# A change to a kernel

A Trainium2 kernel in Tile for eight cores. Each change is traced through the code before it is run; then its result is given, and at the end why.

## The inputs

From the reference program:

~~~python
kernel_name = 'mk_seq_postln_d1_jaxref_r8_859f54'
~~~

The reference program's inputs, by name, type and shape, before any split over the cores:

~~~text
L0_attn_x: bfloat16 [1, 2048, 128]
L0_attn_Wqkv: bfloat16 [1536, 128]
L0_attn_Wo: bfloat16 [128, 512]
L0_ffn_ln_g: bfloat16 [128]
L0_ffn_ln_b: bfloat16 [128]
L0_ffn_aw1: bfloat16 [128, 512]
L0_ffn_ab1: bfloat16 [512]
L0_ffn_aw2: bfloat16 [512, 128]
L0_ffn_ab2: bfloat16 [128]
L0_ffn_gate_w: bfloat16 [128, 6]
L0_ffn_gate_b: bfloat16 [6]
L0_ffn_ew1: bfloat16 [6, 128, 256]
L0_ffn_eb1: bfloat16 [6, 256]
L0_ffn_ew2: bfloat16 [6, 256, 128]
L0_ffn_eb2: bfloat16 [6, 128]
L0_ffn_gens: bfloat16 [4, 128, 128]
L0_ffn_gc_w: bfloat16 [256, 1]
L0_ffn_gc_b: bfloat16 [1]
~~~

## The kernel

This version passes the check below.

~~~python
import numpy as np
import ml_dtypes
from concourse import mybir
import concourse.bass as bass
from concourse.masks import make_identity
BF = mybir.dt.bfloat16
F32 = mybir.dt.float32
F32R = mybir.dt.float32r
I32 = mybir.dt.int32
U32 = mybir.dt.uint32
AF = mybir.ActivationFunctionType
OP = mybir.AluOpType
AX = mybir.AxisListType
ET = mybir.EngineType
T = 2048
D = 128
HD = 64
NEG = -1.0e30
EPS = 1e-5
SAFE = 70.0
LIM = 16.0 * SAFE
EPS2 = EPS * EPS / (1.0 + EPS)
KX = float(np.sqrt(128.0 / (1.0 + EPS)))
K1 = float(np.sqrt(128.0))
B_H = 0
B_AB = 2048
B_EX = 2200
B_EPS = 2976
B_G = 2980
B_W = 3008
CW = 648
def input_shard_spec():
    return {
        "L0_attn_Wqkv": (("core_a", "core_b", "hbm"), None),
        "L0_ffn_gens": (("core_a", "core_b"), None, None),
    }
def _tables():
    bf = ml_dtypes.bfloat16
    pos = np.arange(T, dtype=np.float32)[:, None]
    div = np.exp(np.arange(0, HD, 2, dtype=np.float32) * np.float32(-np.log(10000.0) / HD)).astype(np.float32)
    ang = (pos * div).astype(np.float32)
    pe = np.stack([np.sin(ang), np.cos(ang)], axis=-1).reshape(T, HD)
    pet = np.concatenate([pe.T, pe.T], axis=0)
    c = np.zeros((128, CW), np.float32)
    c[:, 0:128] = np.eye(128)
    s = np.arange(128)[:, None]
    t = np.arange(128)[None, :]
    c[:, 128:256] = np.where(t < s, 0.0, 1.0)
    c[:, 256:384] = np.eye(128) - 1.0 / 128.0
    c[:, 384:512] = np.where(t < s, NEG, 0.0)
    c[:64, 512:576] = 1.0
    c[64:, 576:640] = 1.0
    c[:, 640:648] = np.arange(8)[None, :]
    return np.concatenate([c, pet], axis=1).astype(bf)
def kernel(tc, ins, outs):
    nc = tc.nc
    P = 128
    x = ins["L0_attn_x"]
    out = outs[0]
    tab_d = nc.inline_tensor(_tables(), name="tab")
    pid = nc.sync.partition_id()
    groups = [list(range(8))]
    V = nc.vector
    stt = nc.vector.scalar_tensor_tensor
    mm = nc.tensor.matmul
    with (
        tc.sbuf_pool(name="sb", bufs=1) as sb,
        tc.sbuf_pool(name="wk", bufs=2) as wk,
        tc.sbuf_pool(name="pp", bufs=6) as ppool,
        tc.psum_pool(name="psS", bufs=2) as psS,
        tc.psum_pool(name="psO", bufs=2) as psO,
        tc.psum_pool(name="psM", bufs=2) as psM,
    ):
        with tc.manual_schedule(engines={ET.PE, ET.DVE, ET.Activation, ET.SP, ET.Pool}):
            wT = sb.tile([P, 320], BF, name="wT")
            xT = sb.tile([P, T], BF, name="xT")
            cst = sb.tile([P, CW + T], BF, name="cst")
            pet = cst[:, CW : CW + T]
            wq = sb.tile([96, 2, P], BF, name="wq")
            nc.sync.dma_start_transpose(out=xT[:, 0:512], in_=x[0, 0:512, :])
            nc.scalar.dma_start(out=wq[:], in_=ins["L0_attn_Wqkv"][:, :].rearrange("(n p) e -> p n e", p=96))
            nc.scalar.dma_start(out=pet[:, 0:512], in_=tab_d[:, CW : CW + 512])
            nc.sync.dma_start_transpose(out=xT[:, 512:1024], in_=x[0, 512:1024, :])
            nc.scalar.dma_start(out=pet[:, 512:1024], in_=tab_d[:, CW + 512 : CW + 1024])
            nc.sync.dma_start_transpose(out=xT[:, 1024:2048], in_=x[0, 1024:2048, :])
            nc.sync.dma_start(out=cst[:, 0:CW], in_=tab_d[:, 0:CW])
            nc.sync.dma_start(out=pet[:, 1024:2048], in_=tab_d[:, CW + 1024 : CW + 2048])
            nc.scalar.preload_act_table_set("exp_and_others")
            idt = sb.tile([P, P], BF, name="idt")
            make_identity(nc, idt[:])
            ident = idt[:]
            bz = sb.tile([P, B_W], BF, name="bz")
            nc.gpsimd.memset(bz[:], 0.0)
            nc.gpsimd.memset(bz[0:1, B_EPS : B_EPS + 1], float(np.sqrt(128.0 * EPS2)))
            nc.gpsimd.memset(bz[0:1, B_G : B_G + 8], NEG)
            spare = sb.tile([P, 12, 65], F32, name="spare")
            nc.gpsimd.memset(spare[:], 0.0)
            tri = cst[:, 128:256]
            cent = cst[:, 256:384]
            maskT = cst[:, 384:512]
            wz = sb.tile([P, 512], BF, name="wz")
            V.memset(wz[:], 0.0)
            selqk = sb.tile([P, P], BF, name="selqk")
            V.memset(selqk[:], 0.0)
            V.memset(selqk[0:64, 0:64], 1.0)
            V.memset(selqk[64:128, 64:128], 1.0)
            st_ = {}
            NSQ = 3
            def r32(name):
                return sb.tile([P, 256], F32R, name=name)
            gen = sb.tile([P, 256], BF, name="gen")
            nc.sync.dma_start(out=gen[:, 0:128], in_=ins["L0_ffn_gens"][0, :, :])
            nc.sync.dma_start_transpose(out=gen[:, 128:256], in_=ins["L0_ffn_gens"][0, :, :])
            B1 = r32("B1")
            nc.gpsimd.tensor_scalar(B1[:], gen[:], 1.0 / (1 << NSQ), None, OP.mult)
            idp = sb.tile([P, 256], F32, name="idp")
            nc.gpsimd.tensor_copy(idp[:, 0:128], ident)
            nc.gpsimd.tensor_copy(idp[:, 128:256], ident)
            BI = sb.tile([P, 256], F32, name="BI")
            nc.gpsimd.tensor_tensor(BI[:], B1[:], idp[:], OP.add)
            P1 = sb.tile([P, 256], F32, name="P1")
            nc.gpsimd.tensor_scalar(P1[:], B1[:], 0.25, None, OP.mult)
            nc.gpsimd.tensor_tensor(P1[:], P1[:], idp[:], OP.add)
            st_.update(B1=B1, BI=BI, P1=P1)
            a2T = sb.tile([P, 512], BF, name="a2T")
            nc.sync.dma_start_transpose(out=a2T[:], in_=ins["L0_ffn_aw2"][:, :])
            e2T = sb.tile([P, 1536], BF, name="e2T")
            e2v = ins["L0_ffn_ew2"][:, :, :].rearrange("e h d -> (e h) d")
            nc.sync.dma_start_transpose(out=e2T[:, 0:1024], in_=e2v[0:1024, :])
            nc.sync.dma_start_transpose(out=e2T[:, 1024:1536], in_=e2v[1024:1536, :])
            lsum = sb.tile([P, P], F32, name="lsum")
            V.memset(lsum[:], 0.0)
            V.memset(lsum[0:1, :], 1.0)
            V.memset(lsum[64:65, :], 1.0)
            ones = sb.tile([P, P], BF, name="ones")
            V.memset(ones[:], 1.0)
            va = sb.tile([P, 16, HD + 1], BF, name="va")
            V.memset(va[:, :, HD : HD + 1], 1.0)
            nhalf = sb.tile([P, 2], F32, name="nhalf")
            V.memset(nhalf[:], -0.5)
            sgn = sb.tile([P, 129], F32, name="sgn")
            V.memset(sgn[:, 0:128], -0.5)
            V.memset(sgn[:, 128:129], 0.5)
            u2 = [sb.tile([P, 129], F32, name=f"u2{h}") for h in range(2)]
            for h in range(2):
                nc.gpsimd.memset(u2[h][:, 128:129], float(np.sqrt(128.0 * EPS)))
            keep = sb.tile([P, 1], F32, name="keep")
            V.memset(keep[:], 1.0)
            pz = psM.tile([P, 512], F32, name="m")
            for _ in range(6):
                mm(pz[:], lhsT=wz[:, 0:128], rhs=wz[:], start=True, stop=True)
            pw = psS.tile([P, 2, 512], F32, name="s")[:, 0, :]
            for n in range(2):
                mm(pw[:, 96 * n : 96 * n + 96], lhsT=wq[:, n, :], rhs=ident[0:96, 0:96], start=True, stop=True)
            for _ in range(2):
                mm(pz[:], lhsT=wz[:, 0:128], rhs=wz[:], start=True, stop=True)
            V.tensor_copy(wT[:, 0:192], pw[:, 0:192])
            V.tensor_copy(wT[:, 192:256], wT[:, 64:128])
            V.tensor_copy(wT[:, 256:320], wT[:, 0:64])
            A = sb.tile([P, T], BF, name="A")
            B = sb.tile([P, T], BF, name="B")
            sq = sb.tile([P, T], BF, name="sq")
            nmx = sb.tile([P, 4], F32, name="nmx")
            run = sb.tile([P, 4], F32, name="run")
            sc = sb.tile([P, 3], F32, name="sc")
            flag = sb.tile([1, 1], I32, name="flag")
            pb_ = {}
            pa_ = {}
            def proj(c):
                cs = slice(512 * c, 512 * c + 512)
                a_ = psM.tile([P, 512], F32, name="m")[:]
                pa_[c] = a_
                mm(a_, lhsT=wT[:, 0:128], rhs=xT[:, cs], start=True, stop=False)
                mm(a_, lhsT=ident, rhs=pet[:, cs], start=False, stop=True)
            def projb(c):
                cs = slice(512 * c, 512 * c + 512)
                pb_[c] = psO.tile([P, 512], F32, name="o")
                mm(pb_[c][:], lhsT=wT[:, 192:320], rhs=xT[:, cs], start=True, stop=True)
            def aevac(c):
                cs = slice(512 * c, 512 * c + 512)
                if c < 2:
                    nc.scalar.activation(sq[:, cs], pa_[c], AF.Square)
                nc.scalar.activation(A[:, cs], pa_[c], AF.Identity)
            def badd(c):
                cs = slice(512 * c, 512 * c + 512)
                V.tensor_tensor(B[:, cs], pb_[c][:], pet[:, cs], OP.add)
            def swap(c):
                cs = slice(512 * c, 512 * c + 512)
                nc.sync.dma_start(out=B[0:64, cs], in_=A[64:128, cs])
                nc.sync.dma_start(out=B[64:128, cs], in_=A[0:64, cs])
            def square(c):
                cs = slice(512 * c, 512 * c + 512)
                V.tensor_tensor(sq[:, cs], A[:, cs], A[:, cs], OP.mult)
            pn_ = {}
            def bn(c):
                cs = slice(512 * c, 512 * c + 512)
                if c == 0:
                    pn = psS.tile([P, 2, 512], F32, name="s")[:, 0, :]
                else:
                    pn = psM.tile([P, 512], F32, name="m")[:]
                pn_[c] = pn
                mm(pn, lhsT=selqk[:], rhs=sq[:, cs], start=True, stop=True)
                V.tensor_reduce(nmx[:, c : c + 1], pn, AX.X, OP.max)
                if c > 0:
                    V.tensor_reduce(run[:, c : c + 1], nmx[:, 0 : c + 1], AX.X, OP.max)
            def bl(c):
                pn = pn_[c]
                src = nmx if c == 0 else run
                mm(pn[:, 0:1], lhsT=lsum[:], rhs=src[:, c : c + 1], start=True, stop=True)
                if c < 3:
                    V.tensor_scalar(sc[:, c : c + 1], pn[:, 0:1], LIM, 0.125, OP.is_le, OP.mult)
                else:
                    V.tensor_scalar(flag[:], pn[0:1, 0:1], LIM, None, OP.is_gt)
            pv_ = {}
            def v_mm(g):
                pv = psO.tile([P, 512], F32, name="o") if g == 0 else psM.tile([P, 512], F32, name="m")
                pv_[g] = pv
                for b in range(8):
                    bb = 8 * g + b
                    mm(pv[:, 64 * b : 64 * b + 64], lhsT=xT[:, 128 * bb : 128 * bb + 128], rhs=wT[:, 128:192], start=True, stop=True)
            def v_evac(g):
                src = pv_[g][:].rearrange("p (b d) -> p b d", d=64)
                dst = va[:, 8 * g : 8 * g + 8, 0:HD]
                V.tensor_copy(dst, src)
            an = [sb.tile([P, 8, HD], BF, name=f"an{h}") for h in range(2)]
            rcv = [sb.tile([P, 8, HD], BF, name=f"rcv{h}") for h in range(2)]
            def pieces_of(c):
                d = 4 * c
                r = [[(2 * p, 0, 0), (2 * p + 1, 0, 512)] for p in range(2 * c)]
                r.append([(d, 0, 0), (d + 1, 1, 512), (d + 3, 3, 896)])
                r.append([(d + 2, 2, 0)])
                return [(c, i, len(r), p) for i, p in enumerate(r)]
            po = {}
            stS = {}
            ptS = {}
            def qk(item):
                c, i, n_, piece = item
                s_ = psS.tile([P, 2, 512], F32, name="s")
                sf = s_[:].rearrange("p a b -> p (a b)")
                for (sbk, off, pos) in piece:
                    n = 512 - 128 * off
                    h = pos // 512
                    k_ = (B if h == 0 else A)[64 * h : 64 * h + 64, 128 * sbk : 128 * sbk + 128]
                    q_ = (A if h == 0 else B)[64 * h : 64 * h + 64, 512 * c + 128 * off : 512 * c + 512]
                    mm(sf[:, pos : pos + n], lhsT=k_, rhs=q_, start=(pos % 512 == 0), stop=True, skip_group_check=True)
                for (sbk, off, pos) in piece:
                    if sbk >= 4 * c:
                        mm(sf[:, pos : pos + 128], lhsT=ident, rhs=maskT, start=False, stop=True, skip_group_check=True)
                stS[(c, i)] = sf
            def ex(item):
                c, i, n_, piece = item
                tot = max(pos + 512 - 128 * off for (_, off, pos) in piece)
                pt = ppool.tile([P, 1024], BF, name="pt")
                scale = sc[:, c : c + 1] if c < 2 or (c == 2 and i < 3) else 0.125
                nc.scalar.activation(pt[:, 0:tot], stS[(c, i)][:, 0:tot], AF.Exp, scale=scale)
                ptS[(c, i)] = pt
            def pv(item):
                c, i, n_, piece = item
                if i == 0:
                    po[c] = [psO.tile([P, 512], F32, name="o") for _ in range(2)]
                pt = ptS[(c, i)]
                first = i == 0
                for (sbk, off, pos) in piece:
                    for tb in range(off, 4):
                        last = i == n_ - 1 and tb == 3
                        a = pos + 128 * (tb - off)
                        for h in range(2):
                            mm(
                                po[c][h][:, 65 * tb : 65 * tb + 65], lhsT=pt[64 * h : 64 * h + 64, a : a + 128],
                                rhs=va[64 * h : 64 * h + 64, sbk, :], start=first, stop=last, skip_group_check=True,
                            )
                        first = False
            def evac(c):
                p0, p1 = po[c]
                t1 = wk.tile([P, 260], F32, name="t1")
                if c < 1:
                    V.tensor_copy(t1[:], p1[:, 0:260])
                    V.tensor_tensor(t1[:], t1[:], p0[:, 0:260], OP.add)
                else:
                    stt(t1[:], p1[:, 0:260], keep[:], spare[:, 4 * c - 4 : 4 * c, :].rearrange("p a b -> p (a b)"), OP.mult, OP.add)
                    stt(t1[:], p0[:, 0:260], keep[:], t1[:], OP.mult, OP.add)
                tv = t1[:].rearrange("p (t d) -> p t d", d=65)
                rl = wk.tile([P, 4, 1], F32, name="rl")
                V.reciprocal(rl[:], tv[:, :, 64:65])
                V.tensor_tensor(an[c // 2][:, 4 * (c % 2) : 4 * (c % 2) + 4, :], tv[:, :, 0:64], rl[:].broadcast_to([P, 4, 64]), OP.mult)
            def exchange(h):
                with tc.collective(replica_groups=groups, shared_outs=[rcv[h][:]], sems=1) as cc:
                    (recv,) = cc.sems
                    cc.remote_dma_broadcast_einops(rcv[h][:], an[h][:], remote_sem=recv, rearrange="R p S f -> S p R f")
                    cc.wait_inc(recv, 16, acquire=[rcv[h][:]])
            lo, hi = slice(0, 128), slice(128, 256)
            def pair_mm(l0, r0, l1, r1):
                pe_ = psM.tile([P, 512], F32, name="m")
                mm(pe_[:, 0:128], lhsT=l0, rhs=r0, start=True, stop=True)
                mm(pe_[:, 128:256], lhsT=l1, rhs=r1, start=True, stop=True)
                return pe_[:, 0:256]
            def ex1():
                B1 = st_["B1"]
                B2 = r32("B2")
                V.tensor_copy(B2[:], pair_mm(B1[:, hi], B1[:, lo], B1[:, lo], B1[:, hi]))
                st_["B2"] = B2
            def ex2():
                B1, B2, BI, P1 = st_["B1"], st_["B2"], st_["BI"], st_["P1"]
                B3 = r32("B3")
                V.tensor_copy(B3[:], pair_mm(B2[:, hi], B1[:, lo], B2[:, lo], B1[:, hi]))
                Va = sb.tile([P, 256], F32, name="Va")
                stt(Va[:], B2[:], 1.0 / 20.0, P1[:], OP.mult, OP.add)
                Vt = r32("Vt")
                stt(Vt[:], B3[:], 1.0 / 120.0, Va[:], OP.mult, OP.add)
                st_.update(B3=B3, Vt=Vt)
            def ex3():
                B2, BI = st_["B2"], st_["BI"]
                W = sb.tile([P, 256], F32, name="W")
                stt(W[:], B2[:], 0.5, BI[:], OP.mult, OP.add)
                st_["W"] = W
            def ex4():
                B3, Vt, W = st_["B3"], st_["Vt"], st_["W"]
                X = r32("X0")
                stt(X[:], pair_mm(B3[:, hi], Vt[:, lo], Vt[:, lo], B3[:, hi]), 1.0 / 6.0, W[:], OP.mult, OP.add)
                st_["X"] = X
            def exsq(i):
                X = st_["X"]
                X2 = r32(f"X{i}")
                V.tensor_copy(X2[:], pair_mm(X[:, hi], X[:, lo], X[:, lo], X[:, hi]))
                st_["X"] = X2
            it = pieces_of(0) + pieces_of(1)
            it2 = pieces_of(2) + pieces_of(3)
            proj(0)
            aevac(0)
            projb(0)
            badd(0)
            proj(1)
            aevac(1)
            bn(0)
            projb(1)
            qk(it[0])
            bl(0)
            badd(1)
            proj(2)
            ex(it[0])
            aevac(2)
            swap(2)
            bn(1)
            qk(it[1])
            v_mm(0)
            ex(it[1])
            qk(it[2])
            bl(1)
            ex(it[2])
            proj(3)
            aevac(3)
            swap(3)
            square(2)
            v_evac(0)
            qk(it[3])
            ex(it[3])
            bn(2)
            pv(it[0])
            square(3)
            qk(it[4])
            ex(it[4])
            pv(it[1])
            bl(2)
            qk(it[5])
            evac(0)
            bn(3)
            ex1()
            ex(it[5])
            qk(it2[0])
            ex(it2[0])
            qk(it2[1])
            ex(it2[1])
            pv(it[2])
            pv(it[3])
            qk(it2[2])
            ex(it2[2])
            bl(3)
            pv(it[4])
            pv(it[5])
            wo = sb.tile([P, 512], BF, name="wo")
            nc.sync.dma_start(out=wo[:], in_=ins["L0_attn_Wo"][:, :])
            xTo = sb.tile([P, 2, P], BF, name="xTo")
            for h in range(2):
                nc.sync.dma_start(out=xTo[:, h, :], in_=xT[:, bass.ds(pid * 128 + h * 1024, 128)])
            rows = sb.tile([16, P], BF, name="rows")
            nc.sync.dma_start(out=rows[0:6, :], in_=ins["L0_ffn_eb2"][:, :])
            nc.sync.dma_start(out=rows[6:7, :], in_=ins["L0_ffn_ab2"][:].rearrange("(o f) -> o f", o=1))
            nc.sync.dma_start(out=rows[7:8, :], in_=ins["L0_ffn_ln_g"][:].rearrange("(o f) -> o f", o=1))
            nc.sync.dma_start(out=rows[8:9, :], in_=ins["L0_ffn_ln_b"][:].rearrange("(o f) -> o f", o=1))
            nc.sync.dma_start(out=rows[9:11, :], in_=ins["L0_ffn_gc_w"][:, :].rearrange("(o f) q -> o (f q)", o=2))
            aw1 = sb.tile([P, 512], BF, name="aw1")
            nc.sync.dma_start(out=aw1[:], in_=ins["L0_ffn_aw1"][:, :])
            ew1 = sb.tile([P, 6, 256], BF, name="ew1")
            nc.sync.dma_start(out=ew1[:], in_=ins["L0_ffn_ew1"][:, :, :].rearrange("e d h -> d e h"))
            gw = sb.tile([P, 8], BF, name="gw")
            V.memset(gw[:], 0.0)
            nc.sync.dma_start(out=gw[:, 0:6], in_=ins["L0_ffn_gate_w"][:, :])
            nc.sync.dma_start(out=bz[0:1, 0:512], in_=ins["L0_ffn_ab1"][:].rearrange("(o f) -> o f", o=1))
            nc.sync.dma_start(out=bz[0:1, 512:2048], in_=ins["L0_ffn_eb1"][:, :].rearrange("(o e) h -> o (e h)", o=1))
            nc.sync.dma_start(out=bz[0:1, B_G : B_G + 6], in_=ins["L0_ffn_gate_b"][:].rearrange("(o f) -> o f", o=1))
            gcb = sb.tile([1, 1], BF, name="gcb")
            nc.sync.dma_start(out=gcb[:], in_=ins["L0_ffn_gc_b"][:].rearrange("(o f) -> o f", o=1))
            rv = nc.values_load(flag[0:1, 0:1], engines=[ET.PE, ET.DVE, ET.Activation, ET.Pool, ET.SP])
            with tc.If(rv != 0):
                smt = sb.tile([P, T], F32, name="smt")
                nc.gpsimd.iota(smt[:], pattern=[[1, T]], base=0, channel_multiplier=-1, allow_small_or_imprecise_dtypes=True)
                res = sb.tile([P, 16, 65], F32, name="res")
                V.memset(res[:], 1.0)
                lim = sb.tile([P, 1], F32, name="lim")
                V.memset(lim[:], 0.0)
                qb = sb.tile([HD, P], BF, name="qb")
                sm = sb.tile([P, T], F32, name="sm")
                sx = sb.tile([P, T], BF, name="sx")
                pT = sb.tile([P, 16, P], BF, name="pT")
                sv = sb.tile([P, 8], F32, name="sv")
                with tc.For_i(0, 16, iteration_sync="reg_based") as b:
                    V.tensor_copy(qb[:], A[0:HD, bass.ds(b * 128, 128)])
                    V.tensor_scalar(sm[:], smt[:], lim[:], NEG, OP.is_gt, OP.mult)
                    for g in range(4):
                        sp_ = psM.tile([P, 512], F32, name="m")
                        mm(sp_[:], lhsT=qb[:], rhs=B[0:HD, 512 * g : 512 * g + 512], start=True, stop=True)
                        V.tensor_tensor(sm[:, 512 * g : 512 * g + 512], sm[:, 512 * g : 512 * g + 512], sp_[:], OP.add)
                    V.tensor_reduce(sv[:, 0:1], sm[:], AX.X, OP.max)
                    V.tensor_scalar(sv[:, 1:2], sv[:, 0:1], -0.125, None, OP.mult)
                    nc.scalar.activation(sx[:], sm[:], AF.Exp, bias=sv[:, 1:2], scale=0.125)
                    for g in range(4):
                        tp = psM.tile([P, 512], F32, name="m")
                        for j in range(4):
                            mm(tp[:, 128 * j : 128 * j + 128], lhsT=sx[:, 512 * g + 128 * j : 512 * g + 128 * j + 128], rhs=ident, start=True, stop=True)
                        V.tensor_copy(pT[:, 4 * g : 4 * g + 4, :].rearrange("p a b -> p (a b)"), tp[:])
                    ro = psM.tile([P, 512], F32, name="m")
                    for k in range(16):
                        mm(ro[:, 0:65], lhsT=pT[:, k, :], rhs=va[:, k, :], start=(k == 0), stop=(k == 15))
                    V.reciprocal(sv[:, 2:3], ro[:, 64:65])
                    V.tensor_scalar(res[:, bass.ds(b, 1), 0:64].rearrange("p o d -> p (o d)"), ro[:, 0:64], sv[:, 2:3], None, OP.mult)
                    V.tensor_scalar(lim[:], lim[:], 128.0, None, OP.add)
                V.tensor_copy(an[0][:, 0:4, :], res[:, 0:4, 0:64])
                V.tensor_copy(spare[:], res[:, 4:16, :])
                V.memset(keep[:], 0.0)
                nc.gpsimd.memset(A[0:64, 1536:2048], 0.0)
                nc.gpsimd.memset(B[64:128, 1536:2048], 0.0)
            qk(it2[3])
            ex(it2[3])
            evac(1)
            exchange(0)
            def prep_small():
                pc = psM.tile([P, 512], F32, name="m")
                mm(pc[:, 0:11], lhsT=rows[0:11, :], rhs=ident[0:11, 0:11], start=True, stop=True)
                colf = sb.tile([P, 16], F32, name="colf")
                V.tensor_copy(colf[:, 0:11], pc[:, 0:11])
                colb = sb.tile([P, 16], BF, name="colb")
                V.tensor_copy(colb[:, 0:11], pc[:, 0:11])
                gk = sb.tile([P, 1], F32, name="gk")
                V.tensor_scalar(gk[:], pc[:, 7:8], KX, None, OP.mult)
                ca = sb.tile([P, 130], BF, name="ca")
                nc.gpsimd.tensor_copy(ca[:, 0:128], cent)
                nc.gpsimd.tensor_copy(ca[:, 128:129], colb[:, 9:10])
                cb = sb.tile([P, 130], F32R, name="cb")
                nc.gpsimd.tensor_copy(cb[:, 0:128], cent)
                nc.gpsimd.tensor_copy(cb[:, 128:129], colf[:, 10:11])
                nc.gpsimd.tensor_copy(cb[:, 129:130], colf[:, 10:11])
                iota = sb.tile([P, 8], F32, name="iota")
                nc.gpsimd.tensor_copy(iota[:], cst[:, 640:648])
                st_.update(colf=colf, colb=colb, gk=gk, ca=ca, cb=cb, iota=iota)
            woT = sb.tile([P, 4, P], BF, name="woT")
            def prep_wo():
                ps = psM.tile([P, 512], F32, name="m")
                for j in range(4):
                    mm(ps[:, 128 * j : 128 * j + 128], lhsT=wo[:, 128 * j : 128 * j + 128], rhs=cent, start=True, stop=True)
                V.tensor_copy(woT[:].rearrange("p a b -> p (a b)"), ps[:])
            eall = sb.tile([P, 8, 256], BF, name="eall")
            def exlast():
                X = st_["X"]
                eb = sb.tile([P, 256], BF, name="eb")
                V.tensor_copy(eb[:], pair_mm(X[:, hi], X[:, lo], X[:, lo], X[:, hi]))
                with tc.collective(replica_groups=groups, shared_outs=[eall[:]], sems=1) as cc:
                    (recv,) = cc.sems
                    cc.remote_dma_broadcast_einops(eall[:], eb[:], remote_sem=recv, repeat="R p f -> S p R f")
                    cc.wait_inc(recv, 16, acquire=[eall[:]])
            RC = sb.tile([P, 129], BF, name="RC")
            def exR1():
                E = [eall[:, 2 * i, 0:128] for i in range(4)]
                ETr = [eall[:, 2 * i, 128:256] for i in range(4)]
                pr1 = psM.tile([P, 512], F32, name="m")
                mm(pr1[:, 0:128], lhsT=ETr[2], rhs=E[3], start=True, stop=True)
                mm(pr1[:, 128:256], lhsT=E[1], rhs=ETr[0], start=True, stop=True)
                r1 = r32("r1")
                V.tensor_copy(r1[:], pr1[:, 0:256])
                st_["r1"] = r1
            def exR2():
                r1 = st_["r1"]
                pr2 = psM.tile([P, 512], F32, name="m")
                mm(pr2[:, 0:128], lhsT=r1[:, 0:128], rhs=r1[:, 128:256], start=True, stop=True)
                RT = sb.tile([P, 128], F32R, name="RT")
                V.tensor_copy(RT[:], pr2[:, 0:128])
                st_["RT"] = RT
            def exR3():
                pr3 = psM.tile([P, 512], F32, name="m")
                mm(pr3[:, 0:130], lhsT=st_["RT"][:], rhs=st_["cb"][:], start=True, stop=True)
                V.tensor_scalar(RC[:], pr3[:, 0:129], 0.25, None, OP.mult)
            w2 = sb.tile([P, 16, 129], BF, name="w2")
            def prep_a2(g):
                ps = psM.tile([P, 512], F32, name="m")
                for j in range(2):
                    k = 2 * g + j
                    mm(ps[:, 129 * j : 129 * j + 129], lhsT=a2T[:, 128 * k : 128 * k + 128], rhs=st_["ca"][:, 0:129], start=True, stop=True)
                if g == 1:
                    mm(ps[0:1, 260:389], lhsT=st_["colb"][:, 6:7], rhs=st_["ca"][:, 0:129], start=True, stop=True)
                V.tensor_copy(w2[:, 2 * g : 2 * g + 2, :].rearrange("p a b -> p (a b)"), ps[:, 0:258])
                if g == 1:
                    V.tensor_copy(bz[0:1, B_AB : B_AB + 128], ps[0:1, 260:388])
                    V.tensor_tensor(bz[0:1, B_AB + 128 : B_AB + 129], ps[0:1, 388:389], gcb[:], OP.add)
            def prep_e2(g):
                ps = (psM if g % 2 else psO).tile([P, 512], F32, name="m" if g % 2 else "o")
                for j in range(3):
                    k = 3 * g + j
                    mm(ps[:, 129 * j : 129 * j + 129], lhsT=e2T[:, 128 * k : 128 * k + 128], rhs=RC[:], start=True, stop=True)
                dst = w2[:, 4 + 3 * g : 7 + 3 * g, :].rearrange("p a b -> p (a b)")
                if g < 2:
                    nc.scalar.activation(dst, ps[:, 0:387], AF.Identity)
                else:
                    V.tensor_copy(dst, ps[:, 0:387])
            er = sb.tile([6, 129], BF, name="er")
            sel = sb.tile([6, 6, P], BF, name="sel")
            nc.gpsimd.tensor_copy(sel[:], idt[0:6, 0:6].rearrange("p (e o) -> p e o", o=1).broadcast_to([6, 6, P]))
            def prep_eb():
                ps = psM.tile([P, 512], F32, name="m")
                mm(ps[0:6, 0:129], lhsT=st_["colb"][:, 0:6], rhs=RC[:], start=True, stop=True)
                V.tensor_copy(er[:], ps[0:6, 0:129])
            pre_ = {}
            def pre(h):
                if h == 0:
                    pa = psM.tile([P, 512], F32, name="m")[:]
                    qa = [pa[:, 0:256], pa[:, 256:512]]
                else:
                    tt_ = psS.tile([P, 2, 512], F32, name="s")
                    py = tt_[:, 1, :]
                    qa = [tt_[:, 0, 0:256], tt_[:, 1, 256:512]]
                def resid():
                    mm(py[:, 128:129], lhsT=ones[:], rhs=bz[:, B_EPS : B_EPS + 1], start=True, stop=False, skip_group_check=True)
                    mm(py[:, 0:128], lhsT=xTo[:, h, :], rhs=cent, start=False, stop=False, skip_group_check=True)
                if h == 1:
                    resid()
                rv_ = rcv[h][:].rearrange("p r f -> p (r f)")
                for j in range(4):
                    mm(qa[j // 2][:, 128 * (j % 2) : 128 * (j % 2) + 128], lhsT=rv_[:, 128 * j : 128 * j + 128], rhs=ident,
                       start=(h == 0 or j < 2), stop=True, skip_group_check=True)
                aT = wk.tile([P, 4, P], BF, name="aT")
                if h == 0:
                    V.tensor_copy(aT[:].rearrange("p a b -> p (a b)"), pa)
                else:
                    V.tensor_copy(aT[:, 0:2, :].rearrange("p a b -> p (a b)"), qa[0])
                    nc.scalar.activation(aT[:, 2:4, :].rearrange("p a b -> p (a b)"), qa[1], AF.Identity)
                yield
                if h == 0:
                    py = psM.tile([P, 512], F32, name="m")[:]
                    resid()
                for j in range(4):
                    mm(py[:, 0:128], lhsT=aT[:, j, :], rhs=woT[:, j, :], start=False, stop=(j == 3), skip_group_check=True)
                ss = wk.tile([P, 4], F32, name="ss")
                jk = wk.tile([P, 129], F32, name="jk")
                if h == 0:
                    yb = sb.tile([P, 129], F32, name="yb")
                    V.tensor_copy(yb[:], py[:, 0:129])
                    py = yb[:]
                    stt(jk[:], py, 1.0, py, OP.mult, OP.mult, accum_out=ss[:, 0:1])
                else:
                    nc.scalar.activation(jk[:], py[:, 0:129], AF.Square, accum_out=ss[:, 0:1])
                nc.gpsimd.tensor_tensor(ss[:, 1:2], ss[:, 0:1], nhalf[:, 0:1], OP.pow)
                nc.gpsimd.tensor_scalar(ss[:, 2:3], ss[:, 0:1], 128.0 * (EPS - EPS2), None, OP.add)
                nc.gpsimd.tensor_tensor(ss[:, 3:4], ss[:, 2:3], nhalf[:, 0:1], OP.pow)
                yield
                xh = wk.tile([P, P], BF, name="xh")
                V.tensor_scalar(xh[:], py[:, 0:128], ss[:, 1:2], None, OP.mult)
                yield
                px = psM.tile([P, 512], F32, name="m")[:, 0:128] if h == 0 else qa[0][:, 0:128]
                mm(px, lhsT=xh[:], rhs=ident, start=True, stop=True, skip_group_check=True)
                xnT = wk.tile([P, P], BF, name="xnT")
                V.tensor_scalar(xnT[:], px, st_["gk"][:], st_["colf"][:, 8:9], OP.mult, OP.add)
                x1 = wk.tile([P, P], F32, name="x1")
                V.tensor_scalar(x1[:], py[:, 0:128], ss[:, 3:4], 2.0 * K1, OP.mult, OP.mult)
                pre_[h] = (x1, xnT)
            ob = [sb.tile([P, P], BF, name=f"ob{h}") for h in range(2)]
            oall = [sb.tile([P, 8, P], BF, name=f"oall{h}") for h in range(2)]
            pab_ = {}
            hid_ = {}
            ph_ = {}
            def ffn_fill(h, g):
                ph = psS.tile([P, 2, 512], F32, name="s")
                for b in range(2):
                    for j in range(4):
                        k = 8 * g + 4 * b + j
                        mm(ph[:, b, 128 * j : 128 * j + 128], lhsT=bz[:, 128 * k : 128 * k + 128], rhs=ones[:], start=(j == 0), stop=False, skip_group_check=True)
                ph_[(h, g)] = ph
            def ffn_gate0(h):
                pab = psM.tile([P, 512], F32, name="m")
                pab_[h] = pab
                mm(pab[:, 0:129], lhsT=ones[:], rhs=bz[:, B_AB : B_AB + 129], start=True, stop=False, skip_group_check=True)
            pg_ = {}
            def ffn_gate1(h):
                pg = psM.tile([P, 512], F32, name="m")
                pg_[h] = pg
                mm(pg[:, 0:8], lhsT=ones[:], rhs=bz[:, B_G : B_G + 8], start=True, stop=False, skip_group_check=True)
                mm(pg[:, 0:8], lhsT=pre_[h][1][:], rhs=gw[:], start=False, stop=True, skip_group_check=True)
            def ffn_hid(h, g):
                xnT = pre_[h][1]
                if g == 0:
                    hid_[h] = wk.tile([P, 16, P], BF, name="hid")
                ph = ph_[(h, g)]
                for b in range(2):
                    for j in range(4):
                        k = 8 * g + 4 * b + j
                        if k < 4:
                            w_ = aw1[:, 128 * k : 128 * k + 128]
                        else:
                            w_ = ew1[:, (k - 4) // 2, 128 * ((k - 4) % 2) : 128 * ((k - 4) % 2) + 128]
                        mm(ph[:, b, 128 * j : 128 * j + 128], lhsT=w_, rhs=xnT[:], start=False, stop=(j == 3), skip_group_check=True)
                nc.scalar.activation(hid_[h][:, 8 * g : 8 * g + 8, :].rearrange("p a b -> p (a b)"), ph[:].rearrange("p a b -> p (a b)"), AF.Gelu)
            gt_ = {}
            def ffn_gate2(h):
                lg = wk.tile([P, 8], F32, name="lg")
                V.tensor_copy(lg[:], pg_[h][:, 0:8])
                m8 = wk.tile([P, 8], F32, name="m8")
                V.max(m8[:], lg[:])
                df = wk.tile([P, 1], F32, name="df")
                V.tensor_tensor(df[:], m8[:, 1:2], m8[:, 0:1], OP.subtract)
                ix = wk.tile([P, 8], U32, name="ix")
                V.max_index(ix[:], m8[:], lg[:])
                ixf = wk.tile([P, 2], F32, name="ixf")
                V.tensor_copy(ixf[:], ix[:, 0:2])
                tA = wk.tile([P, 8], F32, name="tA")
                V.tensor_scalar(tA[:], st_["iota"][:], ixf[:, 0:1], None, OP.is_equal)
                sA = wk.tile([P, 8], F32, name="sA")
                stt(sA[:], st_["iota"][:], ixf[:, 1:2], tA[:], OP.is_equal, OP.add)
                dA = wk.tile([P, 8], F32, name="dA")
                stt(dA[:], st_["iota"][:], ixf[:, 1:2], tA[:], OP.is_equal, OP.subtract)
                gt_[h] = (df, sA, dA)
            def ffn_gate3(h):
                df, sA, dA = gt_[h]
                th = wk.tile([P, 1], F32, name="th")
                nc.scalar.activation(th[:], df[:], AF.Tanh, scale=0.5)
                wv = wk.tile([P, 8], F32, name="wv")
                stt(wv[:], dA[:], th[:], sA[:], OP.mult, OP.add)
                gt_[h] = wv
            acc_ = {}
            ua_ = {}
            def ffn_abel(h):
                pab = pab_[h]
                for j in range(4):
                    mm(pab[:, 0:129], lhsT=hid_[h][:, j, :], rhs=w2[:, j, :], start=False, stop=(j == 3), skip_group_check=True)
                acc = wk.tile([P, 129], F32, name="acc")
                V.tensor_tensor(acc[:], pab[:, 0:129], sgn[:], OP.mult)
                ua = wk.tile([P, P], F32, name="ua")
                V.tensor_tensor(ua[:], pre_[h][0][:], pab[:, 0:128], OP.add)
                acc_[h] = acc
                ua_[h] = ua
            pex_ = {}
            def ffn_ebias(h, g):
                pe_ = psO.tile([P, 512], F32, name="o")
                pex_[(h, g)] = pe_
                for j in range(2):
                    mm(pe_[:, 129 * j : 129 * j + 129], lhsT=sel[:, 2 * g + j, :], rhs=er[:], start=(j == 0), stop=False, skip_group_check=True)
            def ffn_exp(h, g):
                pe_ = pex_[(h, g)]
                for j in range(2):
                    e = 2 * g + j
                    for k in range(2):
                        mm(pe_[:, 129 * j : 129 * j + 129], lhsT=hid_[h][:, 4 + 2 * e + k, :], rhs=w2[:, 4 + 2 * e + k, :], start=False, stop=(k == 1), skip_group_check=True)
                for j in range(2):
                    e = 2 * g + j
                    a2 = wk.tile([P, 129], F32, name="acc")
                    stt(a2[:], pe_[:, 129 * j : 129 * j + 129], gt_[h][:, e : e + 1], acc_[h][:], OP.mult, OP.add)
                    acc_[h] = a2
            def ffn_out(h):
                acc, ua = acc_[h], ua_[h]
                zt = wk.tile([P, 1], F32, name="zt")
                nc.scalar.activation(zt[:], acc[:, 128:129], AF.Tanh)
                V.tensor_tensor(ua[:], ua[:], acc[:, 0:128], OP.add)
                stt(u2[h][:, 0:128], acc[:, 0:128], zt[:], ua[:], OP.mult, OP.add)
                s2 = wk.tile([P, 2], F32, name="s2")
                jk = wk.tile([P, 129], F32, name="jk")
                stt(jk[:], u2[h][:], 1.0, u2[h][:], OP.mult, OP.mult, accum_out=s2[:, 0:1])
                nc.gpsimd.tensor_tensor(s2[:, 1:2], s2[:, 0:1], nhalf[:, 0:1], OP.pow)
                V.tensor_scalar(ob[h][:], u2[h][:, 0:128], s2[:, 1:2], K1, OP.mult, OP.mult)
            def gather(h):
                with tc.collective(replica_groups=groups, shared_outs=[oall[h][:]], sems=1) as cc:
                    (recv,) = cc.sems
                    cc.remote_dma_broadcast_einops(oall[h][:], ob[h][:], remote_sem=recv, repeat="R p f -> S p R f")
                    cc.wait_inc(recv, 16, acquire=[oall[h][:]])
                nc.sync.dma_start(out=out[0, 1024 * h : 1024 * h + 1024, :].rearrange("(r p) e -> p r e", p=P), in_=oall[h][:])
            pg0 = pre(0)
            nx = lambda g: next(g, None)
            q_ = lambda k: (qk(it2[k]), ex(it2[k]))
            v_ = lambda k: pv(it2[k])
            ex2()
            q_(4)
            v_mm(1)
            v_evac(1)
            v_(0)
            q_(5)
            v_(1)
            ex3()
            prep_wo()
            v_(2)
            q_(6)
            v_(3)
            ex4()
            q_(7)
            prep_small()
            v_(4)
            v_(5)
            q_(8)
            exsq(1)
            evac(2)
            prep_a2(0)
            q_(9)
            exsq(2)
            v_(6)
            v_(7)
            q_(10)
            nx(pg0)
            v_(8)
            q_(11)
            exlast()
            v_(9)
            q_(12)
            nx(pg0)
            v_(10)
            q_(13)
            nx(pg0)
            v_(11)
            prep_a2(1)
            ffn_fill(0, 0)
            nx(pg0)
            v_(12)
            v_(13)
            exR1()
            evac(3)
            exchange(1)
            exR2()
            exR3()
            ffn_gate1(0)
            warm = wk.tile([P, 1], F32, name="warm")
            nc.scalar.activation(warm[:], keep[:], AF.Gelu)
            ffn_hid(0, 0)
            prep_e2(2)
            prep_eb()
            prep_e2(3)
            ffn_fill(0, 1)
            ffn_hid(0, 1)
            ffn_gate2(0)
            ffn_gate3(0)
            prep_e2(0)
            prep_e2(1)
            ffn_gate0(0)
            ffn_abel(0)
            pg1 = pre(1)
            nx(pg1)
            ffn_ebias(0, 0)
            ffn_ebias(0, 1)
            nx(pg1)
            ffn_exp(0, 0)
            ffn_gate0(1)
            ffn_fill(1, 0)
            nx(pg1)
            ffn_exp(0, 1)
            nx(pg1)
            ffn_gate1(1)
            ffn_hid(1, 0)
            ffn_fill(1, 1)
            ffn_hid(1, 1)
            ffn_gate2(1)
            ffn_ebias(0, 2)
            ffn_exp(0, 2)
            ffn_gate3(1)
            ffn_out(0)
            gather(0)
            ffn_abel(1)
            ffn_ebias(1, 0)
            ffn_ebias(1, 1)
            ffn_exp(1, 0)
            ffn_exp(1, 1)
            ffn_ebias(1, 2)
            ffn_exp(1, 2)
            ffn_out(1)
            gather(1)
~~~

## The check

Each version is built for the chip and then run in the instruction-level simulator with its race detector on. The run must end, and the outputs must be finite and agree with the reference within bounds. A version can fail by a data race, a semaphore race, a deadlock, NaN or inf, wrong values, a read of memory that it has not written, or a refusal by the build. The simulator fills memory that was never written with NaN and refuses most reads of bytes that still belong to an earlier tile. Tile gives a tile its slot at its first write; tiles of one tag take their slots in the order in which the code first writes them, while other ready work may be reordered; a deadlock over slots is found when the kernel is built.

## Change 1, to the kernel above

~~~diff
--- before.py
+++ after.py
@@ -571,12 +571,18 @@
                 nc.gpsimd.tensor_tensor(ss[:, 3:4], ss[:, 2:3], nhalf[:, 0:1], OP.pow)
                 yield
                 xh = wk.tile([P, P], BF, name="xh")
-                V.tensor_scalar(xh[:], py[:, 0:128], ss[:, 1:2], None, OP.mult)
+                if h == 0:
+                    V.tensor_scalar(xh[:], py[:, 0:128], ss[:, 1:2], None, OP.mult)
+                else:
+                    nc.scalar.activation(xh[:], py[:, 0:128], AF.Identity, scale=ss[:, 1:2])
                 yield
                 px = psM.tile([P, 512], F32, name="m")[:, 0:128] if h == 0 else qa[0][:, 0:128]
                 mm(px, lhsT=xh[:], rhs=ident, start=True, stop=True, skip_group_check=True)
                 xnT = wk.tile([P, P], BF, name="xnT")
-                V.tensor_scalar(xnT[:], px, st_["gk"][:], st_["colf"][:, 8:9], OP.mult, OP.add)
+                if h == 0:
+                    V.tensor_scalar(xnT[:], px, st_["gk"][:], st_["colf"][:, 8:9], OP.mult, OP.add)
+                else:
+                    nc.scalar.activation(xnT[:], px, AF.Identity, scale=st_["gk"][:], bias=st_["colf"][:, 8:9])
                 x1 = wk.tile([P, P], F32, name="x1")
                 V.tensor_scalar(x1[:], py[:, 0:128], ss[:, 3:4], 2.0 * K1, OP.mult, OP.mult)
                 pre_[h] = (x1, xnT)
@@ -626,6 +632,7 @@
                 V.tensor_tensor(df[:], m8[:, 1:2], m8[:, 0:1], OP.subtract)
                 ix = wk.tile([P, 8], U32, name="ix")
                 V.max_index(ix[:], m8[:], lg[:])
+                yield
                 ixf = wk.tile([P, 2], F32, name="ixf")
                 V.tensor_copy(ixf[:], ix[:, 0:2])
                 tA = wk.tile([P, 8], F32, name="tA")
@@ -635,6 +642,7 @@
                 dA = wk.tile([P, 8], F32, name="dA")
                 stt(dA[:], st_["iota"][:], ixf[:, 1:2], tA[:], OP.is_equal, OP.subtract)
                 gt_[h] = (df, sA, dA)
+                yield
             def ffn_gate3(h):
                 df, sA, dA = gt_[h]
                 th = wk.tile([P, 1], F32, name="th")
@@ -648,11 +656,11 @@
                 pab = pab_[h]
                 for j in range(4):
                     mm(pab[:, 0:129], lhsT=hid_[h][:, j, :], rhs=w2[:, j, :], start=False, stop=(j == 3), skip_group_check=True)
-                acc = wk.tile([P, 129], F32, name="acc")
+                acc = wk.tile([P, 129], F32, name="acc0")
                 V.tensor_tensor(acc[:], pab[:, 0:129], sgn[:], OP.mult)
                 ua = wk.tile([P, P], F32, name="ua")
                 V.tensor_tensor(ua[:], pre_[h][0][:], pab[:, 0:128], OP.add)
-                acc_[h] = acc
+                acc_[(h, 0)] = acc
                 ua_[h] = ua
             pex_ = {}
             def ffn_ebias(h, g):
@@ -668,8 +676,16 @@
                         mm(pe_[:, 129 * j : 129 * j + 129], lhsT=hid_[h][:, 4 + 2 * e + k, :], rhs=w2[:, 4 + 2 * e + k, :], start=False, stop=(k == 1), skip_group_check=True)
                 for j in range(2):
                     e = 2 * g + j
-                    a2 = wk.tile([P, 129], F32, name="acc")
-                    stt(a2[:], pe_[:, 129 * j : 129 * j + 129], gt_[h][:, e : e + 1], acc_[h][:], OP.mult, OP.add)
+                    a2 = wk.tile([P, 129], F32, name=f"acc{j}")
+                    src = pe_[:, 129 * j : 129 * j + 129]
+                    if e == 1:
+                        V.tensor_scalar(a2[:], src, gt_[h][:, e : e + 1], None, OP.mult)
+                    else:
+                        stt(a2[:], src, gt_[h][:, e : e + 1], acc_[(h, j)][:], OP.mult, OP.add)
+                    acc_[(h, j)] = a2
+                if g == 2:
+                    a2 = wk.tile([P, 129], F32, name="accs")
+                    V.tensor_tensor(a2[:], acc_[(h, 0)][:], acc_[(h, 1)][:], OP.add)
                     acc_[h] = a2
             def ffn_out(h):
                 acc, ua = acc_[h], ua_[h]
@@ -714,64 +730,68 @@
             evac(2)
             prep_a2(0)
             q_(9)
-            exsq(2)
+            nx(pg0)
+            q_(10)
             v_(6)
             v_(7)
-            q_(10)
+            exsq(2)
+            q_(11)
+            v_(8)
             nx(pg0)
-            v_(8)
-            q_(11)
+            q_(12)
+            v_(9)
             exlast()
-            v_(9)
-            q_(12)
-            nx(pg0)
             v_(10)
             q_(13)
             nx(pg0)
             v_(11)
             prep_a2(1)
             ffn_fill(0, 0)
-            nx(pg0)
             v_(12)
             v_(13)
-            exR1()
+            nx(pg0)
             evac(3)
             exchange(1)
-            exR2()
-            exR3()
             ffn_gate1(0)
             warm = wk.tile([P, 1], F32, name="warm")
             nc.scalar.activation(warm[:], keep[:], AF.Gelu)
+            g20 = ffn_gate2(0)
+            g21 = ffn_gate2(1)
             ffn_hid(0, 0)
+            ffn_fill(0, 1)
+            ffn_hid(0, 1)
+            exR1()
+            ffn_gate0(0)
+            exR2()
+            nx(g20)
+            exR3()
+            nx(g20)
+            ffn_gate3(0)
             prep_e2(2)
             prep_eb()
+            pg1 = pre(1)
+            nx(pg1)
+            prep_e2(0)
             prep_e2(3)
-            ffn_fill(0, 1)
-            ffn_hid(0, 1)
-            ffn_gate2(0)
-            ffn_gate3(0)
-            prep_e2(0)
+            ffn_abel(0)
             prep_e2(1)
-            ffn_gate0(0)
-            ffn_abel(0)
-            pg1 = pre(1)
             nx(pg1)
             ffn_ebias(0, 0)
             ffn_ebias(0, 1)
+            ffn_exp(0, 0)
             nx(pg1)
-            ffn_exp(0, 0)
             ffn_gate0(1)
+            nx(pg1)
             ffn_fill(1, 0)
-            nx(pg1)
-            ffn_exp(0, 1)
-            nx(pg1)
+            ffn_hid(1, 0)
             ffn_gate1(1)
-            ffn_hid(1, 0)
             ffn_fill(1, 1)
             ffn_hid(1, 1)
-            ffn_gate2(1)
+            ffn_exp(0, 1)
             ffn_ebias(0, 2)
+            nx(g21)
             ffn_exp(0, 2)
+            nx(g21)
             ffn_gate3(1)
             ffn_out(0)
             gather(0)
~~~

### Trace

1. Hunks, in order.
- `pre`: for h=1, `xh` and `xnT` move to ScalarE, with `scale=ss[:, 1:2]`, `scale=gk` and `bias=colf[:, 8:9]`.
- `ffn_gate2`: gains two `yield`s and becomes a generator.
- `ffn_abel`/`ffn_exp`: tag `acc` splits into `acc0`, `acc1` and `accs`, and the dictionary is keyed `(h, j)`.
- Schedule: `nx(pg0)`, `exsq(2)`, `exlast`, `exR1..3`, `ffn_gate0(0)`, `g20`/`g21`, `pre(1)` and `prep_e2` move. These touch psM tag "m" (2 slots), psS "s" (2 slots of two banks), psO "o" (2 slots) and `pt` (6 slots).

2. ScalarE operands. `nc.scalar.activation(xh[:], py[:, 0:128], AF.Identity, scale=ss[:, 1:2])` reads PSUM and an F32 `[P,1]` operand in SBUF. The Trainium skill gives ACTIVATE as `func(scale * in + bias)`, with both allowed as per-partition pointers. `ss[:, 1:2]` is written by the Pool `pow` in the previous stage of the generator. `gk` and `colf` come from `prep_small()`, which is issued long before. The outputs are BF16 in SBUF, so the 4-byte PSUM write rule is not involved. Legal.

3. Generator counts. `pre` has three yields and needs four `next` calls. `pg0` is advanced after `q_(9)`, after `v_(8)`, after `q_(13)` and after `v_(13)`: four. `pg1` is advanced after `pre(1)`, after `prep_e2(1)`, after `ffn_exp(0, 0)` and after `ffn_gate0(1)`: four. `pre_[1]` exists before `ffn_gate1(1)`. `g20` and `g21` each get two calls. The second call sets `gt_[h]` before the yield, ahead of `ffn_gate3(h)`. No stage is skipped.

4. Accumulators. `ffn_abel` sets `acc_[(h, 0)]`. For e=0, `stt` reads `acc_[(h, 0)]`. For e=1, `tensor_scalar` starts `acc1` without a predecessor. For e=2..5, j=0 and j=1 read their own chains. At g==2, `accs` is the sum, and `ffn_out` reads `acc_[h]`. The total is the same in another association. Each chain keeps one old and one new tile, which fits bufs=2. All names are written before they are read.

5. `pt` slots. At `q_(10)`, the pending items are 6 to 10, five of six. Then `v_(6)` and `v_(7)` free two, and `q_(11)` leaves 8 to 11. The maximum is five, so the tag closes.

6. psS. Does `ffn_fill(0, 1)` or `pre(1)` run out? `ffn_fill(0, 0)` takes one slot, and the slots of `q_(12)` and `q_(13)` are freed by their `ex`. `ffn_hid(0, 0)` and `ffn_hid(0, 1)` both precede `pre(1)`, and their Gelu frees both slots. `tt_` takes one, `ffn_fill(1, 0)` the other, and `ffn_fill(1, 1)` comes after the fourth `nx(pg1)`, which reads `py` last. This closes by that order.

7. psO. `evac(3)` frees `po[3]` before `prep_e2(2)` and `prep_e2(0)`. Their evacuations follow at once. `ffn_ebias(0, 0)` and `(0, 1)` hold both, and `ffn_ebias(0, 2)` follows `ffn_exp(0, 1)`. Never three at a time.

8. psM up to the FFN. `nx(pg0)` stage 1 writes `pa`, which is copied into `aT` at once. `exsq(2)`, `py` copied into `yb`, `exlast`, `prep_a2(1)` and `px` are each emptied inside their own function. When `ffn_gate1(0)` is reached, both "m" slots are free or about to be freed by work already issued.

9. psM from `ffn_gate1(0)`, by hand.
- `ffn_gate1(0)`: `pg = psM.tile([P, 512], F32, name="m")` takes slot 0. Its only reader is `V.tensor_copy(lg[:], pg_[h][:, 0:8])`, which is in the first part of `ffn_gate2(0)`.
- `exR1()`: `pr1` takes slot 1, and `V.tensor_copy(r1[:], pr1[:, 0:256])` frees it.
- `ffn_gate0(0)`: `pab` takes slot 1. Its readers are in `ffn_abel(0)`, far below. If slots went round in turn instead, `pab` would want slot 0 and wait for the same `lg` copy even earlier.
- `exR2()`: `pr2 = psM.tile(...)`, first written by its `mm`. Slot 0 still belongs to `pg` and slot 1 to `pab`. A third live tile is requested of two slots.

10. Which instruction would free a slot for `pr2`? Either the `lg` copy, in the first `nx(g20)`, or `ffn_abel(0)`. Both come after `exR2()` in the code. `exR2` also issues `V.tensor_copy(RT[:], pr2[:, 0:128])` on VectorE, ahead of the `lg` copy. So VectorE order is `r1`, `RT`, `lg`. `RT` needs the `pr2` matmul, the `pr2` matmul needs `pg`'s slot, that slot needs `lg`, and `lg` stands behind `RT`. This is a cycle.

11. Can reordering break the cycle? `lg` depends only on `pg`, so a scheduler free to move it could run it before `RT`. The block, however, is `tc.manual_schedule(engines={ET.PE, ET.DVE, ET.Activation, ET.SP, ET.Pool})`, which names VectorE and TensorE among engines kept in written order. The Trainium skill has VectorE's queue as strict FIFO, so nothing at run time lifts `lg` over `RT` either. How far the builder may reorder inside that block is not printed, so some doubt remains.

12. Did the earlier code have the same shape? There `ffn_gate1(0)` held one slot across `prep_eb` and `prep_e2(3)`, each emptied at once in the other slot. `ffn_gate0(0)` came after `ffn_gate2(0)`, and `exR1..3` came before `ffn_gate1(0)`. Two long-lived "m" tiles never stood with a third requested, so it needed no hoisting. The moved `ffn_gate0(0)` creates the third.

13. Remaining psM places. After the `lg` copy, `pab` holds one slot, and `pr3`, `prep_eb` and `prep_e2(3)` use the other in turn. `ffn_abel(0)` precedes `prep_e2(1)`. Later `pab_[1]` and `pg_[1]` hold both, and no further "m" write comes until `g21` frees one. These close.

14. Weighing. Arithmetic, operands and the other tags hold. The one fault is the slot cycle in steps 9 to 11, certain if the listed engines keep written order, and met at build before any value is computed. The forecast is a deadlock on tag "m" at the `pr2` matmul.

Verdict before the run: it deadlocks (chance of passing: 14 in 100).

### Result

The version deadlocked.

~~~text
concourse.bass_interp.DeadlockException: Deadlock detected!
Tile m_995 (needed by I-996, InstMatmult from kernel.py::493) is waiting for a slot of tag 'm' (without tag= or offset=, a tile's tag is its name) of pool 'psM' (bufs=2); all of that tag's slots are held by m_955, m_993.
If the tiles on a line above must be live at the same time, raise bufs= for their tag or give some of them another tag.
Core 0, ins I-998, InstTensorCopy from kernel.py::495 deadlocked waiting for instruction I-996, InstMatmult from kernel.py::493 to complete in instruction I-998
Core 0, ins I-1000, InstTensorCopy from kernel.py::628 deadlocked waiting for instruction I-998, InstTensorCopy from kernel.py::495 to start in instruction I-1000
Core 0, ins I-1002, InstMax from kernel.py::630 deadlocked waiting for instruction I-1000, InstTensorCopy from kernel.py::628 to complete in instruction I-1002
Core 0, ins I-1004, InstTensorTensor from kernel.py::632 deadlocked waiting for instruction I-1002, InstMax from kernel.py::630 to complete in instruction I-1004
Core 0, ins I-1006, InstMaxIndex from kernel.py::634 deadlocked waiting for instruction I-1000, InstTensorCopy from kernel.py::628 to complete in instruction I-1006
Core 0, ins I-1006, InstMaxIndex from kernel.py::634 deadlocked waiting for instruction I-1002, InstMax from kernel.py::630 to complete in instruction I-1006
Core 0, ins I-1006, InstMaxIndex from kernel.py::634 deadlocked waiting for instruction I-1004, InstTensorTensor from kernel.py::632 to start in instruction I-1006
Core 0, ins I-1008, InstMatmult from kernel.py::499 deadlocked waiting for instruction I-998, InstTensorCopy from kernel.py::495 to complete in instruction I-1008
Core 0, ins I-1008, InstMatmult from kernel.py::499 deadlocked waiting for instruction I-996, InstMatmult from kernel.py::493 to start in instruction I-1008
Core 0, ins I-1009, InstTensorScalarPtr from kernel.py::500 deadlocked waiting for instruction I-
~~~

## Trying a fix

Steps 9 and 10 found it: m_995 is `pr2`, I-996 its matmul at line 493, I-998 the `RT` copy and I-1000 the `lg` copy queued behind it. The holders m_955 and m_993 are `pg` and `pab`. The moved `ffn_gate0(0)` is the faulty line.

~~~diff
--- before.py
+++ after.py
@@ -762,7 +762,7 @@
             ffn_hid(0, 1)
             exR1()
-            ffn_gate0(0)
             exR2()
             nx(g20)
+            ffn_gate0(0)
             exR3()
             nx(g20)
~~~

`pr2` now takes the slot that `pr1` leaves, and `pab` takes the one that the `lg` copy frees. `pr3`, `prep_eb` and `prep_e2(3)` then use the other slot in turn until `ffn_abel(0)`. Counts on psS, psO, `pt` and the accumulator tags also close for the rest of the new schedule. The remaining risk is a race or a numerical fault that the deadlock hid, which looks small. Chance of passing: 90 in 100.

The patched version passed the check.

The run confirms that no deadlock, race or wrong value remains in the check; the patched version was not run on a chip. The patch cures the fault. It gives up the early place of the bias matmul of `pab`, which now stands behind the `pr2` matmul on TensorE and ahead of the `pr3` matmul. The text before the run gave `pab` the slot that the `lg` copy frees, and the code does not show that. VectorE runs the `RT` copy first, and that copy frees the slot of `pr2`, so `pab` may take either slot and need not wait for `lg`. The count closes both ways. The rest of the change stays. By the same count, the first `nx(g20)` placed before `exR2()` would also break the cycle, since `lg` would then stand ahead of `RT`; that version was not run.

## Why change 1 failed

The deciding rule comes from the code and the message: tag `m` of pool `psM` has two slots, a slot is held until its tile's last access (for `pg` and `pab` the last reader), and VectorE keeps the written order under `tc.manual_schedule`. The kernel before the change was protected because it ran `exR2()` before `ffn_gate1(0)`, and `ffn_gate0(0)` after `ffn_gate2(0)`.

On a chip. The build stops while the instructions are being ordered, so no program exists and nothing reaches a chip.

The trace in hindsight. The forecast was right, and steps 9 and 10 decided it. Step 5's maximum of five holds only for the moved part: in the unchanged code before `pv(it[2])`, six `pt` tiles are pending, which just fits.

Step 11 left open whether the builder could lift `lg` over `RT`. The message settles it: I-1000 waits for I-998 to start. Step 9's alternative, slots taken round in turn, is also settled, since `m_993` did get a slot and the stop came at `m_995`. The trace named no second fault, and the check of the patched version showed none.

To carry over. When a reorder moves the opening of a long-lived PSUM tile, count the live tiles of its tag at every later first write. Check that the reader which frees a slot does not stand, on an in-order engine, behind work that needs that slot.
